# Order of the sync queue's DMAs in the opening phase: up/gate chunk fetch, split-weight write-back and load of the second half of the activations

A Trainium2 kernel in raw Bass, reviewed for correctness before it was run.

## The reference

~~~python
import numpy as np
import jax
import jax.numpy as jnp
def _softmax(x, axis=-1):
    return jax.nn.softmax(x, axis=axis)
def _gelu(x):
    return jax.nn.gelu(x, approximate=True)
def _silu(x):
    return jax.nn.silu(x)
def _sigmoid(x):
    return jax.nn.sigmoid(x)
def _layernorm(x, axis=-1, eps=1e-05):
    m = jnp.mean(x, axis=axis, keepdims=True)
    v = jnp.var(x, axis=axis, keepdims=True)
    return (x - m) / jnp.sqrt(v + eps)
def _scatter_add(tgt, idx, src, axis=0):
    return tgt.at[idx].add(src)
def _segment_sum(src, seg, n):
    return jax.ops.segment_sum(src, seg, n)
kernel_name = 'mk_macaron_d1_jaxref_r4_623bad'
def setup_inputs(seed: int=0):
    np.random.seed(seed)
    _w = jnp.asarray
    def _L0_attn_setup():
        import jax, jax.numpy as jnp
        import numpy as np
        from jax import lax
        HIDDEN = 512
        INTER = 1024
        NHEADS = 64
        HEADDIM = INTER // NHEADS
        STATE = 128
        NGROUPS = 1
        CONVK = 4
        CHUNK = 64
        CONV_DIM = INTER + 2 * NGROUPS * STATE
        EPS = 1e-05
        DT_MIN, DT_MAX = (0.0, 100.0)
        def _segsum(x):
            l = x.shape[-1]
            xx = jnp.broadcast_to(x[..., None], x.shape + (l,))
            m1 = jnp.tril(jnp.ones((l, l), bool), -1)
            s = jnp.cumsum(jnp.where(m1, xx, 0.0), axis=-2)
            m2 = jnp.tril(jnp.ones((l, l), bool), 0)
            return jnp.where(m2, s, -jnp.inf)
        key = jax.random.key(seed)
        ks = jax.random.split(key, 4)
        B, S = (1, 1024)
        std = 0.02
        return {'hidden_states': jax.random.normal(ks[0], (B, S, HIDDEN), jnp.float32), 'in_proj_w': jax.random.normal(ks[1], (INTER + CONV_DIM + NHEADS, HIDDEN), jnp.float32) * std, 'conv_w': jax.random.normal(ks[2], (CONV_DIM, 1, CONVK), jnp.float32) * std, 'conv_b': jnp.zeros((CONV_DIM,), jnp.float32), 'dt_bias': jnp.ones((NHEADS,), jnp.float32), 'A_log': jnp.log(jnp.arange(1, NHEADS + 1, dtype=jnp.float32)), 'D': jnp.ones((NHEADS,), jnp.float32), 'norm_w': jnp.ones((INTER,), jnp.float32), 'out_proj_w': jax.random.normal(ks[3], (HIDDEN, INTER), jnp.float32) * std}
    _L0_attn_in = _L0_attn_setup()
    def _L0_ffn_setup():
        import jax, jax.numpy as jnp
        import numpy as np
        HIDDEN = 512
        INTER = 2048
        SCALE = 64.0
        def fwht(x):
            orig_shape = x.shape
            n = orig_shape[-1]
            x = x.reshape(-1, n)
            h = 1
            while h < n:
                x = x.reshape(-1, n // (2 * h), 2, h)
                a, b = (x[:, :, 0, :], x[:, :, 1, :])
                x = jnp.stack([a + b, a - b], axis=2).reshape(-1, n)
                h *= 2
            return (x / jnp.sqrt(jnp.asarray(n, x.dtype))).reshape(orig_shape)
        key = jax.random.key(seed)
        ks = jax.random.split(key, 8)
        inp = jax.random.normal(ks[0], (4, 512, HIDDEN), dtype=jnp.float32)
        SU_ug = jnp.where(jax.random.bernoulli(ks[1], 0.5, (HIDDEN,)), 1.0, -1.0).astype(jnp.float32)
        SU_dp = jnp.where(jax.random.bernoulli(ks[2], 0.5, (INTER,)), 1.0, -1.0).astype(jnp.float32)
        Wscale_ug = jax.random.uniform(ks[3], (2 * INTER,), jnp.float32, 0.5, 1.5)
        Wscale_dp = jax.random.uniform(ks[4], (HIDDEN,), jnp.float32, 0.5, 1.5)
        W_up = jax.random.normal(ks[5], (INTER, HIDDEN), dtype=jnp.float32) * 0.02
        W_gate = jax.random.normal(ks[6], (INTER, HIDDEN), dtype=jnp.float32) * 0.02
        W_down = jax.random.normal(ks[7], (HIDDEN, INTER), dtype=jnp.float32) * 0.02
        return {'input': inp, 'SU_ug': SU_ug, 'SU_dp': SU_dp, 'Wscale_ug': Wscale_ug, 'Wscale_dp': Wscale_dp, 'W_up': W_up, 'W_gate': W_gate, 'W_down': W_down}
    _L0_ffn_in = _L0_ffn_setup()
    _d = {'L0_attn_hidden_states': _L0_attn_in['hidden_states'], 'L0_attn_in_proj_w': _L0_attn_in['in_proj_w'], 'L0_attn_conv_w': _L0_attn_in['conv_w'], 'L0_attn_conv_b': _L0_attn_in['conv_b'], 'L0_attn_dt_bias': _L0_attn_in['dt_bias'], 'L0_attn_A_log': _L0_attn_in['A_log'], 'L0_attn_D': _L0_attn_in['D'], 'L0_attn_norm_w': _L0_attn_in['norm_w'], 'L0_attn_out_proj_w': _L0_attn_in['out_proj_w'], 'L0_ffn_SU_ug': _L0_ffn_in['SU_ug'], 'L0_ffn_SU_dp': _L0_ffn_in['SU_dp'], 'L0_ffn_Wscale_ug': _L0_ffn_in['Wscale_ug'], 'L0_ffn_Wscale_dp': _L0_ffn_in['Wscale_dp'], 'L0_ffn_W_up': _L0_ffn_in['W_up'], 'L0_ffn_W_gate': _L0_ffn_in['W_gate'], 'L0_ffn_W_down': _L0_ffn_in['W_down']}
    _x0 = _d['L0_attn_hidden_states']
    _d['L0_attn_hidden_states'] = jax.random.normal(jax.random.fold_in(jax.random.key(seed), 1), (4, 512, 512), dtype=_x0.dtype)
    del _x0
    return _d
def reference(L0_attn_hidden_states, L0_attn_in_proj_w, L0_attn_conv_w, L0_attn_conv_b, L0_attn_dt_bias, L0_attn_A_log, L0_attn_D, L0_attn_norm_w, L0_attn_out_proj_w, L0_ffn_SU_ug, L0_ffn_SU_dp, L0_ffn_Wscale_ug, L0_ffn_Wscale_dp, L0_ffn_W_up, L0_ffn_W_gate, L0_ffn_W_down):
    def _L0_attn_ref(hidden_states, in_proj_w, conv_w, conv_b, dt_bias, A_log, D, norm_w, out_proj_w):
        import jax, jax.numpy as jnp
        import numpy as np
        from jax import lax
        HIDDEN = 512
        INTER = 1024
        NHEADS = 64
        HEADDIM = INTER // NHEADS
        STATE = 128
        NGROUPS = 1
        CONVK = 4
        CHUNK = 64
        CONV_DIM = INTER + 2 * NGROUPS * STATE
        EPS = 1e-05
        DT_MIN, DT_MAX = (0.0, 100.0)
        def _segsum(x):
            l = x.shape[-1]
            xx = jnp.broadcast_to(x[..., None], x.shape + (l,))
            m1 = jnp.tril(jnp.ones((l, l), bool), -1)
            s = jnp.cumsum(jnp.where(m1, xx, 0.0), axis=-2)
            m2 = jnp.tril(jnp.ones((l, l), bool), 0)
            return jnp.where(m2, s, -jnp.inf)
        Bsz, S, _ = hidden_states.shape
        proj = hidden_states @ in_proj_w.T
        gate, xBC, dt = jnp.split(proj, [INTER, INTER + CONV_DIM], axis=-1)
        xBC_t = xBC.transpose(0, 2, 1)
        xBC_t = lax.conv_general_dilated(xBC_t, conv_w, (1,), [(CONVK - 1, 0)], dimension_numbers=('NCH', 'OIH', 'NCH'), feature_group_count=CONV_DIM)
        xBC = jax.nn.silu((xBC_t + conv_b[None, :, None]).transpose(0, 2, 1))
        x, Bmat, Cmat = jnp.split(xBC, [INTER, INTER + NGROUPS * STATE], axis=-1)
        A = -jnp.exp(A_log.astype(jnp.float32))
        dt = jnp.clip(jax.nn.softplus(dt + dt_bias), DT_MIN, DT_MAX)
        x = x.reshape(Bsz, S, NHEADS, HEADDIM).astype(jnp.float32)
        Bmat = jnp.tile(Bmat.reshape(Bsz, S, NGROUPS, STATE).astype(jnp.float32), (1, 1, NHEADS // NGROUPS, 1))
        Cmat = jnp.tile(Cmat.reshape(Bsz, S, NGROUPS, STATE).astype(jnp.float32), (1, 1, NHEADS // NGROUPS, 1))
        pad = (CHUNK - S % CHUNK) % CHUNK
        D_res = D[..., None] * jnp.pad(x, ((0, 0), (0, pad), (0, 0), (0, 0)))
        x = x * dt[..., None]
        Adt = A * dt
        def chunk(t):
            t = jnp.pad(t, ((0, 0), (0, pad)) + ((0, 0),) * (t.ndim - 2))
            return t.reshape(t.shape[0], -1, CHUNK, *t.shape[2:])
        x_c, A_c, B_c, C_c = (chunk(x), chunk(Adt), chunk(Bmat), chunk(Cmat))
        A_c = A_c.transpose(0, 3, 1, 2)
        A_cum = jnp.cumsum(A_c, axis=-1)
        L = jnp.exp(_segsum(A_c))
        G = jnp.einsum('bclhn,bcshn->bclsh', C_c, B_c)
        M = G * L.transpose(0, 2, 3, 4, 1)
        Y_diag = jnp.einsum('bclsh,bcshp->bclhp', M, x_c)
        decay_states = jnp.exp(A_cum[..., -1:] - A_cum)
        B_decay = B_c * decay_states.transpose(0, 2, 3, 1)[..., None]
        states = jnp.einsum('bclhn,bclhp->bchpn', B_decay, x_c)
        states = jnp.concatenate([jnp.zeros_like(states[:, :1]), states], axis=1)
        decay_chunk = jnp.exp(_segsum(jnp.pad(A_cum[..., -1], ((0, 0), (0, 0), (1, 0)))))
        new_states = jnp.einsum('bhzj,bjhpn->bzhpn', decay_chunk, states)
        states = new_states[:, :-1]
        state_decay_out = jnp.exp(A_cum).transpose(0, 2, 3, 1)
        Y_off = jnp.einsum('bclhn,bchpn->bclhp', C_c, states) * state_decay_out[..., None]
        y = (Y_diag + Y_off).reshape(Bsz, -1, NHEADS, HEADDIM) + D_res
        y = y[:, :S].reshape(Bsz, S, INTER)
        y = y * jax.nn.silu(gate)
        var = jnp.mean(jnp.square(y), axis=-1, keepdims=True)
        y = y * lax.rsqrt(var + EPS) * norm_w
        return y @ out_proj_w.T
    def _L0_ffn_ref(input, SU_ug, SU_dp, Wscale_ug, Wscale_dp, W_up, W_gate, W_down):
        import jax, jax.numpy as jnp
        import numpy as np
        HIDDEN = 512
        INTER = 2048
        SCALE = 64.0
        def fwht(x):
            orig_shape = x.shape
            n = orig_shape[-1]
            x = x.reshape(-1, n)
            h = 1
            while h < n:
                x = x.reshape(-1, n // (2 * h), 2, h)
                a, b = (x[:, :, 0, :], x[:, :, 1, :])
                x = jnp.stack([a + b, a - b], axis=2).reshape(-1, n)
                h *= 2
            return (x / jnp.sqrt(jnp.asarray(n, x.dtype))).reshape(orig_shape)
        n = SU_ug.shape[0]
        x = input.reshape(-1, n)
        x = fwht(x * SU_ug) / SCALE
        x_up = x @ W_up.T * (Wscale_ug[:INTER] * SCALE)
        x_gate = x @ W_gate.T * (Wscale_ug[INTER:] * SCALE)
        x = jax.nn.silu(x_gate) * x_up
        x = fwht(x * SU_dp) / SCALE
        x = x @ W_down.T * (Wscale_dp * SCALE)
        return x.reshape(input.shape)
    x = L0_attn_hidden_states
    x = x + 0.5 * _L0_ffn_ref(_layernorm(x, axis=-1), L0_ffn_SU_ug, L0_ffn_SU_dp, L0_ffn_Wscale_ug, L0_ffn_Wscale_dp, L0_ffn_W_up, L0_ffn_W_gate, L0_ffn_W_down)
    x = x + _L0_attn_ref(_layernorm(x, axis=-1), L0_attn_in_proj_w, L0_attn_conv_w, L0_attn_conv_b, L0_attn_dt_bias, L0_attn_A_log, L0_attn_D, L0_attn_norm_w, L0_attn_out_proj_w)
    x = x + 0.5 * _L0_ffn_ref(_layernorm(x, axis=-1), L0_ffn_SU_ug, L0_ffn_SU_dp, L0_ffn_Wscale_ug, L0_ffn_Wscale_dp, L0_ffn_W_up, L0_ffn_W_gate, L0_ffn_W_down)
    return x
_drawn_inputs = setup_inputs
def setup_inputs(seed=0):
    import zlib
    import numpy as np
    out = dict(_drawn_inputs(seed))
    spreads = {'L0_attn_conv_b': (0.0, 0.1),
     'L0_attn_dt_bias': (1.0, 0.2),
     'L0_attn_D': (1.0, 0.2),
     'L0_attn_norm_w': (1.0, 0.2)}
    factors = {}
    for name, (base, spread) in spreads.items():
        noise = np.random.default_rng([zlib.crc32(name.encode()), seed]).standard_normal(out[name].shape)
        drawn = base * np.exp(spread * noise) if base else spread * noise
        out[name] = jnp.asarray(drawn.astype(out[name].dtype))
    for name, factor in factors.items():
        out[name] = (out[name] * factor).astype(out[name].dtype)
    return out
~~~

## The kernel before

This version passed the check below.

Parts that the change does not touch are left out, as marked.

~~~python
from contextlib import ExitStack
import math
import numpy as np
import concourse.bass as bass
from concourse import mybir
F32 = mybir.dt.float32
F32R = mybir.dt.float32r
ALU = mybir.AluOpType
ACT = mybir.ActivationFunctionType
P = 128
BATCH, SEQ, HID = 4, 512, 512
TOK = BATCH * SEQ
NT = TOK // P
KH = HID // P
FF = 2048
CH = 256
NC = FF // CH
FB = FF // P
TPG = 512 // P
INTER, STATE, HEADS, HDIM = 1024, 128, 64, 16
NB = INTER // P
HPB = P // HDIM
NIN = 2 * NB + 3
BI_B, BI_C, BI_DT = 2 * NB, 2 * NB + 1, 2 * NB + 2
NCK = SEQ // P
EPS = 1e-5
C_H, C_I4, C_I2, C_END = 0, P, 2 * P, 2 * P + HEADS
_c = np.cumsum([0, KH, FB, 1, 1, NB, 40, 10, NB, HID]).tolist()
P_SUG, P_SUD, P_ALOG, P_DTB, P_D, P_CW, P_CB, P_NW, P_WDP, P_END = _c
PASSES = ((0, 0), (0, 1), (1, 0))
# ... lines 31 to 48 left out
def program(nc, x, wug, wsc, wdn, win, wout, cst, par, out):
    ug_s = nc.dram_tensor("ug_split", [NC, P, 2 * KH * 2 * CH], F32, kind="Internal").ap()
    dn_s = nc.dram_tensor("dn_split", [NC, P, 2 * 2 * HID], F32, kind="Internal").ap()
    in_s = nc.dram_tensor("in_split", [NIN + 1, P, 2 * HID], F32, kind="Internal").ap()
    out_s = nc.dram_tensor("out_split", [NB, P, 2 * HID], F32, kind="Internal").ap()
    mid_s = nc.dram_tensor("down_half", [P, FB, HID], F32, kind="Internal").ap()
    cum_m = nc.dram_tensor("cum_move", [NB, 2 * HPB, SEQ], F32, kind="Internal").ap()
    cum_s = nc.dram_tensor("cum_stay", [2, SEQ // 64, HEADS, 64], F32, kind="Internal").ap()
    with ExitStack() as ctx:
        res = ctx.enter_context(nc.sbuf_tensor("res", [P, NT, HID], F32))
        cs = ctx.enter_context(nc.sbuf_tensor("cs", [P, C_END], F32))
        pr = ctx.enter_context(nc.sbuf_tensor("pr", [P, P_WDP], F32))
        sug = ctx.enter_context(nc.sbuf_tensor("sug", [P, KH], F32))
        sud = ctx.enter_context(nc.sbuf_tensor("sud", [P, FB], F32))
        acol = ctx.enter_context(nc.sbuf_tensor("acol", [P, 1], F32))
        i2r = ctx.enter_context(nc.sbuf_tensor("i2r", [P, HEADS], F32R))
        ones = ctx.enter_context(nc.sbuf_tensor("ones", [P, P], F32))
        xn = ctx.enter_context(nc.sbuf_tensor("xn", [P, TPG, HID], F32))
        with nc.sbuf_tensor("raw", [P, 2, KH, 2 * CH], F32) as raw:
            pass
        fxT = ctx.enter_context(nc.sbuf_tensor("fxT", [P, 2, KH, SEQ], F32R))
        with nc.sbuf_tensor("draw", [P, 2, 2, HID], F32) as draw:
            pass
        wi = [ctx.enter_context(nc.sbuf_tensor(f"wi{i}", [P, 2, KH, P], F32R)) for i in range(2)]
        with nc.sbuf_tensor("last", [P, 2, HID], F32) as last:
            pass
        with nc.sbuf_tensor("parts", [P, 3, 2, HID], F32R) as parts:
            pass
        wj = [ctx.enter_context(nc.sbuf_tensor(f"wj{i}", [P, 2, KH, P], F32R)) for i in range(3)]
        xT = ctx.enter_context(nc.sbuf_tensor("xT", [P, 2, KH, SEQ], F32R))
        sc = ctx.enter_context(nc.sbuf_tensor("sc", [P, NC, 4], F32))
        gate = ctx.enter_context(nc.semaphore("gate"))
        projected = ctx.enter_context(nc.semaphore("projected"))
        wi_full = [ctx.enter_context(nc.semaphore(f"wi_full{i}")) for i in range(2)]
        wj_full = [ctx.enter_context(nc.semaphore(f"wj_full{i}")) for i in range(3)]
        banks = [ctx.enter_context(nc.psum_tensor(f"bank{i}", [P, 512], F32)) for i in range(8)]
        s = dict(res=res, cs=cs, pr=pr, sug=sug, sud=sud, acol=acol, i2r=i2r, ones=ones, xn=xn, banks=banks, raw=raw, draw=draw,
                 last=last, parts=parts, fxT=fxT, wi=wi, wj=wj, xT=xT, sc=sc, gate=gate, projected=projected, wi_full=wi_full, wj_full=wj_full)
        begin(nc, s, x, wug, wsc, wdn, win, wout, cst, par, ug_s, dn_s, in_s, out_s, mid_s)
        mixer(nc, s, ug_s, dn_s, wsc, in_s, out_s, cum_m, cum_s, out)
def rsqrt(eng, ch, y, v, t, scale=1.0):
    I32 = mybir.dt.int32
    ch.step(eng.tensor_scalar(v, v, scale, EPS, ALU.mult, ALU.add))
    ch.step(eng.tensor_scalar(y.bitcast(I32), v.bitcast(I32), 1, None, ALU.arith_shift_right))
    ch.done(eng.tensor_scalar(v, v, -0.5, None, ALU.mult))
    ch.sync()
    ch.step(eng.tensor_scalar(y.bitcast(I32), y.bitcast(I32), -1.0, float(0x5F3759DF), ALU.mult, ALU.add))
    for i in range(4):
        if i == 2:
            yield
        ch.step(eng.tensor_tensor(t, y, y, ALU.mult))
        ch.step(eng.tensor_tensor(t, t, v, ALU.mult))
        ch.step(eng.scalar_tensor_tensor(y, t, 1.5, y, ALU.add, ALU.mult))
def normalize(dve, st, mv, xn, tiles, ch, free):
    for i, t in enumerate(tiles):
        ch.done(dve.bn_stats(st[:, i, :], t))
    yield
    yield from roots(dve, st, mv, ch)
    yield
    mean, var, d, rstd = (mv[:, i, :] for i in range(4))
    for i, t in enumerate(tiles):
        sem = free(i)
        dve.tensor_scalar(xn[:, i, :], t, mean[:, i:i + 1], rstd[:, i:i + 1], ALU.subtract, ALU.mult).then_inc(sem, 1)
def roots(dve, st, mv, ch):
    ch.sync()
    mean, var, d, rstd = (mv[:, i, :] for i in range(4))
    ch.done(dve.tensor_tensor(mean, st[:, :, 1], st[:, :, 4], ALU.add))
    ch.done(dve.tensor_tensor(var, st[:, :, 2], st[:, :, 5], ALU.add))
    ch.step(dve.tensor_tensor(d, st[:, :, 1], st[:, :, 4], ALU.subtract))
    ch.done(dve.tensor_scalar(mean, mean, 0.5, None, ALU.mult))
    ch.step(dve.scalar_tensor_tensor(d, d, 0.25, d, ALU.mult, ALU.mult))
    ch.step(dve.scalar_tensor_tensor(var, var, 1.0 / HID, d, ALU.mult, ALU.add))
    yield from rsqrt(dve, ch, rstd, var, d)
def begin(nc, s, x, wug, wsc, wdn, win, wout, cst, par, ug_s, dn_s, in_s, out_s, mid_s):
    res, cs, pr, banks, xn, sug, sud, raw, draw, last, parts, fxT, wi, wj, sc = (
        s[n] for n in "res cs pr banks xn sug sud raw draw last parts fxT wi wj sc".split())
    s_g0, s_wi, s_wj, s_in = s["gate"], s["wi_full"], s["wj_full"], s["projected"]
    UNITS = 2 * NC
    PQ = P // FB
    turns = {}
    for key in ([("ug", 0, k) for k in range(KH)] + [("x", 0, t) for t in range(TPG)] + [("x", 1, t) for t in range(TPG)]
                + [("ug", 1, 0), ("dn", 0, 0), ("ug", 1, 1), ("dn", 0, 1), ("ug", 1, 2), ("ug", 1, 3)]):
        turns[key] = len(turns)
    for n in range(2, UNITS - 2):
        for key in (("dn", n // 2, n % 2), ("ug", n // 2 + 1, 2 * (n % 2)), ("ug", n // 2 + 1, 2 * (n % 2) + 1)):
            turns[key] = len(turns)
    for key in [("dn", NC - 1, 0), ("dn", NC - 1, 1)] + [("x", c, t) for c in (2, 3) for t in range(TPG)]:
        turns[key] = len(turns)
    halves, holder, freed = {}, {}, {}
    for n in range(2, UNITS - 1):
        for i, key in enumerate((("dn", n // 2, n % 2), ("ug", n // 2 + 1, 2 * (n % 2)), ("ug", n // 2 + 1, 2 * (n % 2) + 1))
                                if n < UNITS - 2 else (("dn", NC - 1, 0), ("dn", NC - 1, 1))):
            freed[key] = holder.get(i)
            holder[i] = key
            halves[key] = (len(halves), i, n)
    with ExitStack() as ctx:
        def sb(name, shape, dt=F32):
            return ctx.enter_context(nc.sbuf_tensor(f"b_{name}", shape, dt))
        def sem(name):
            return ctx.enter_context(nc.semaphore(f"b_{name}"))
        xT = [s["xT"], sb("xT1", [P, 2, KH, SEQ], F32R)]
        turned = xT + [fxT, xT[0]]
        wu = [sb(f"wu{i}", [P, 2, KH, 2 * CH], F32R) for i in range(2)]
        wd = [sb(f"wd{i}", [P, 2, 2, HID], F32R) for i in range(2)]
        sil, hf = sb("sil", [P, 2, SEQ]), sb("hf", [P, 2, SEQ])
        hb = sb("hb", [P, 2, 2, 2, SEQ], F32R)
        t1 = sb("t1", [P, KH, 2 * CH])
        mraw = sb("mraw", [P, 2, HID])
        Hr = sb("Hr", [P, P], F32R)
        msp = sb("msp", [P, 2, 2, HID], F32R)
        wdp, eight, H16 = sb("wdp", [P, HID]), sb("eight", [P, PQ]), sb("H16", [P, P])
        st, mv = sb("st", [P, 2 * TPG, 6]), sb("mv", [P, 4, 2 * TPG])
        s_par, s_c, s_ex, s_x0, s_x1, s_x, s_sc = (sem(n) for n in "par c ex x0 x1 x sc".split())
        s_g, s_gv, s_gc, s_gp, s_gw, s_gs = (sem(n) for n in "g gv gc gp gw gs".split())
        s_gl = [sem(f"gl{i}") for i in range(FB)]
        s_tm, s_th, s_tl, s_b0, s_fb, s_us, s_ds = (sem(n) for n in "tm th tl b0 fb us ds".split())
        s_fr, s_dr, s_mr, s_ms = ([sem(f"{n}{i}") for i in range(2)] for n in ("fr", "dr", "mr", "ms"))
        s_mhi, s_mlo, s_mlv, s_own, s_mv, s_row = (sem(n) for n in "mhi mlo mlv own mv row".split())
        s_ph, s_pl = sem("ph"), sem("pl")
        s_u, s_sil, s_h, s_hi, s_lo, s_d, s_acc = (sem(n) for n in "u sil h hi lo d acc".split())
        U, D, T = banks[0:4], banks[4:8], banks[6:8]
        H, I = cs[:, C_H:C_H + P], cs[:, C_I4:C_I4 + P]
        def ck(c):
            return slice(c * P, (c + 1) * P)
        def group_tile(i):
            if i < 8:
                return res[:, 2 * TPG + i, :]
            if i < 12:
                return draw[:, (i - 8) // 2, i % 2, :]
            return (mraw if i < 14 else last)[:, i % 2, :]
        def by_vector(i):
            return i >= 8 and i % 2 == 0
        def copies(i):
            return len([n for n in range(i) if not by_vector(n)])
        def scaled_before(i):
            return len([n for n in range(i) if by_vector(n)])
        def turn_bank(key):
            i = turns[key]
            return U[i % 4] if i < 8 else U[key[2]] if key[:2] == ("x", 3) else T[i % 2]
        def untransformed(key):
            kind, c, k = key
            return (raw if kind == "ug" else draw)[:, c % 2, k, :]
        def halves_of(n):
            return [key for key, at in halves.items() if at[2] == n]
        def down_bank(n, t):
            return D[t] if n < UNITS - 1 else D[t % 3]
        def unit_turns(n):
            c, g = n // 2, n % 2
            if n == 0:
                return (), (("x", 1, 0), ("x", 1, 1)), (("x", 1, 2), ("x", 1, 3)), ()
            if n == 1:
                return (), (("ug", 1, 0), ("dn", 0, 0)), (("ug", 1, 1), ("dn", 0, 1)), (("ug", 1, 2), ("ug", 1, 3))
            if n == UNITS - 2:
                return (("dn", c, 0),), (("dn", c, 1),), (("x", 2, 0), ("x", 2, 1)), (("x", 2, 2), ("x", 2, 3))
            if n == UNITS - 1:
                return (), (), (), ()
            return (("dn", c, g),), (("ug", c + 1, 2 * g),), (("ug", c + 1, 2 * g + 1),), ()
        def mixer_block(m):
            return (win, in_s, m) if m <= NIN else (wout, out_s, m - NIN - 1)
        def low_done(eng, m):
            if 0 <= m <= NIN:
                eng.wait_ge(s_mlo, m + 1)
            elif m > NIN:
                eng.wait_ge(s_mlv, m - NIN)
        block = ctx.enter_context(nc.Block())
        @block.sync
        def _(sp):
            def fetch(c):
                if c >= 4:
                    sp.wait_ge(s_pl, halves["ug", c - 2, KH - 1][0] + 1)
                elif c >= 2:
                    sp.wait_ge(s_tm, turns["ug", c - 2, KH - 1] + 1)
                sp.dma_start(raw[:, c % 2].rearrange("p k n -> p (k n)"), wug[c]).then_inc(s_fr[c % 2], 16)
            def fetch_down(c):
                if c >= 3:
                    sp.wait_ge(s_pl, halves["dn", c - 2, 1][0] + 1)
                elif c >= 2:
                    sp.wait_ge(s_tm, turns["dn", c - 2, 1] + 1)
                sp.dma_start(draw[:, c % 2], mid_s[:, 2 * c:2 * c + 2, :]).then_inc(s_dr[c % 2], 16)
            def keep_up(c):
                sp.wait_ge(s_tl, turns["ug", c, KH - 1] + 1)
                sp.dma_start(ug_s[c], wu[c % 2][:].rearrange("p h k n -> p (h k n)").bitcast(F32)).then_inc(s_us, 16)
            def keep_down(c):
                sp.wait_ge(s_tl, turns["dn", c, 1] + 1)
                sp.dma_start(dn_s[c], wd[c % 2][:].rearrange("p h k n -> p (h k n)").bitcast(F32)).then_inc(s_ds, 16)
            def load_block(m):
                src, _, at = mixer_block(m)
                low_done(sp, m - 2)
                sp.dma_start(mraw[:, m % 2], src[at]).then_inc(s_mr[m % 2], 16)
            def keep_block(m):
                _, dst, at = mixer_block(m)
                low_done(sp, m)
                sp.dma_start(dst[at], msp[:, m % 2].rearrange("p h n -> p (h n)").bitcast(F32)).then_inc(s_ms[m % 2], 16)
            def load_ahead():
                sp.wait_ge(s_pl, len(halves))
                sp.wait_ge(s_ms[0], 16 * (BI_DT // 2 + 1))
                for i, block_at in enumerate((BI_DT, BI_B)):
                    sp.dma_start(wi[i][:].rearrange("p h k n -> p (h k n)").bitcast(F32), in_s[block_at]).then_inc(s_wi[i], 16)
                sp.wait_ge(s_tm, turns["dn", NC - 1, 1] + 1)
                sp.wait_ge(s_us, 16)
                src = ug_s[0].rearrange("p (k n) -> p k n", n=2 * CH)
                for i, kind in enumerate((0, 2, 1)):
                    sp.dma_start(wj[i][:].rearrange("p h k m -> p (h k) m").bitcast(F32), src[:, :, ck(kind)]).then_inc(s_wj[i], 16)
            xt = x.rearrange("(t p) n -> p t n", p=P)
            sp.dma_start(cs[:, 0:C_I2], cst[:, 0:C_I2]).then_inc(s_par, 16)
            sp.dma_start(cs[:, C_I2:C_END], cst[:, 5 * P:5 * P + HEADS]).then_inc(s_par, 16)
            sp.dma_start(pr[:], par[:, 0:P_WDP]).then_inc(s_par, 16)
            sp.dma_start(wdp[:], par[:, P_WDP:P_END]).then_inc(s_par, 16)
            def load_group(i):
                sp.dma_start(group_tile(i), wdn[PQ * i:PQ * (i + 1)].rearrange("i (a n) -> (i a) n", a=FB)).then_inc(s_gl[i], 16)
            fetch(0)
            load_group(0)
            load_group(1)
            sp.dma_start(res[:, 0:TPG, :], xt[:, 0:TPG, :]).then_inc(s_x0, 16)
            load_group(2)
            load_group(3)
            sp.dma_start(res[:, TPG:2 * TPG, :], xt[:, TPG:2 * TPG, :]).then_inc(s_x1, 16)
            sp.wait_ge(s_x0, 16)
            for i in range(4, 12):
                load_group(i)
            fetch(1)
            for i in range(12, FB):
                load_group(i)
            sp.dma_start(sc[:], wsc.rearrange("c p n -> p c n")).then_inc(s_sc, 16)
            for i in range(FB):
                if i < 4:
                    sp.wait_ge(s_gp, i + 1)
                elif by_vector(i):
                    sp.wait_ge(s_gv, scaled_before(i) + 1)
                else:
                    sp.wait_ge(s_gw, copies(i) - 3)
                sp.dma_start(mid_s[PQ * i:PQ * (i + 1)].rearrange("i a n -> (i a) n"), group_tile(i)).then_inc(s_gs, 16)
                if i == 4:
                    fetch(2)
                if i == 8:
                    keep_up(0)
            sp.wait_ge(s_gs, 16 * FB)
            fetch_down(0)
            fetch_down(1)
            sp.dma_start(res[:, 2 * TPG:NT, :], xt[:, 2 * TPG:NT, :]).then_inc(s_x, 16)
            fetch(3)
            keep_down(0)
            fetch_down(2)
            keep_up(1)
            for c in range(1, NC):
                m = 4 * (c - 1)
                load_block(m)
                load_block(m + 1)
                for i in range(2):
                    keep_block(m + i)
                    load_block(m + 2 + i)
                if c == NC - 1:
                    load_ahead()
                keep_block(m + 2)
                if c + 3 < NC:
                    fetch(c + 3)
                keep_down(c)
                if c + 2 < NC:
                    fetch_down(c + 2)
                keep_block(m + 3)
                if c + 1 < NC:
                    keep_up(c + 1)
            sp.wait_ge(s_x, 16)
            sp.wait_ge(s_us, 16 * NC)
            sp.wait_ge(s_ds, 16 * NC)
            for i in range(2):
                sp.wait_ge(s_ms[i], 32 * (NC - 1))
        @block.gpsimd
        def _(pool):
            def butterflies(c, second):
                r = raw[:, c % 2]
                if not second:
                    pool.wait_ge(s_fr[c % 2], 16 * (c // 2 + 1))
                    wait(pool, s_fb, 4 * (c - 1))
                    for n, op in enumerate((ALU.add, ALU.subtract)):
                        pool.tensor_tensor(t1[:, n::2, :], r[:, 0::2, :], r[:, 1::2, :], op).then_inc(s_fb, 1)
                else:
                    pool.wait_ge(s_fb, 4 * (c - 1) + 2)
                    for n, op in enumerate((ALU.add, ALU.subtract)):
                        pool.tensor_tensor(r[:, 2 * n:2 * n + 2, :], t1[:, 0:2, :], t1[:, 2:4, :], op).then_inc(s_fb, 1)
            def low_block(m):
                if m <= NIN:
                    pool.wait_ge(s_mhi, m + 1)
                    pool.tensor_tensor(msp[:, m % 2, 1, :], mraw[:, m % 2, :], msp[:, m % 2, 0, :].bitcast(F32),
                                       ALU.subtract).then_inc(s_mlo, 1)
            def low_half(key):
                n, slot, _ = halves[key]
                pool.wait_ge(s_ph, n + 1)
                pool.tensor_tensor(parts[:, slot, 1, :], untransformed(key), parts[:, slot, 0, :].bitcast(F32),
                                   ALU.subtract).then_inc(s_pl, 1)
            pool.wait_ge(s_par, 64)
            for i in range(4):
                if i == 2:
                    pool.wait_ge(s_mv, 1)
                pool.wait_ge(s_gc, i + 1)
                pool.tensor_tensor(group_tile(i), group_tile(i), wdp[:], ALU.mult).then_inc(s_gp, 1)
            pool.wait_ge(s_gw, FB // 2)
            butterflies(1, False)
            butterflies(1, True)
            for c in range(NC):
                if c + 2 < NC:
                    butterflies(c + 2, False)
                for g in range(2):
                    if g and c + 2 < NC:
                        butterflies(c + 2, True)
                    for key in halves_of(2 * c + g + 1):
                        low_half(key)
                    if c:
                        low_block(4 * (c - 1) + 2 * g)
                        low_block(4 * (c - 1) + 2 * g + 1)
        @block.tensor
        def _(pe):
            def group_free(i):
                if by_vector(i):
                    pe.wait_ge(s_gv, scaled_before(i) + 1)
                else:
                    pe.wait_ge(s_gc, copies(i) + 1)
            def group(i):
                pe.wait_ge(s_gl[i], 16)
                if i >= 4:
                    group_free(i - 4)
                pe.matmul(banks[4 + i % 4][:], H16[:], group_tile(i), start=True, stop=True).then_inc(s_g, 1)
            def turn(key, after=0):
                kind, c, k = key
                i = turns[key]
                if 1 < after and key[:2] != ("x", 3):
                    pe.wait_ge(s_acc, TPG * (after - 1))
                if key[:2] == ("x", 3):
                    pe.wait_ge(*((s_sil, 2 * UNITS - 1 + k) if k < 2 else (s_h, 2 * UNITS - 3 + k)))
                elif i >= 10:
                    pe.wait_ge(s_tl, i - 1)
                elif i >= 8:
                    group_free(FB - 10 + i)
                elif i >= 4:
                    pe.wait_ge(s_tl, i - 3)
                to = turn_bank(key)
                if kind == "x":
                    pe.wait_ge(s_row, TPG * c + k + 1)
                    for n in range(KH):
                        ins = pe.transpose(to[:, ck(n)], xn[:, k, ck(n)], I)
                elif key in halves:
                    n, slot, _ = halves[key]
                    pe.wait_ge(s_pl, n + 1)
                    for h in range(2):
                        ins = pe.matmul(to[:], Hr[:], parts[:, slot, h, :], start=(h == 0), stop=(h == 1))
                elif kind == "ug":
                    pe.wait_ge(*((s_fb, 4 * c) if c else (s_b0, 4)))
                    ins = pe.matmul(to[:], H, raw[:, c % 2, k, :], start=True, stop=True)
                else:
                    pe.wait_ge(s_dr[c % 2], 16 * (c // 2 + 1))
                    ins = pe.matmul(to[:], H, draw[:, c % 2, k, :], start=True, stop=True)
                ins.then_inc(s_tm, 1)
            def up(n, j):
                c, g = n // 2, n % 2
                if j == 0:
                    if n < 2:
                        pe.wait_ge(s_tl, turns["x", g, TPG - 1] + 1)
                    pe.wait_ge(s_tl, turns["ug", c, KH - 1] + 1)
                wait(pe, s_sil if j < 2 else s_h, 2 * n - 1 + j % 2)
                for k in range(KH):
                    for i, (a, b) in enumerate(PASSES):
                        ins = pe.matmul(U[j][:], wu[c % 2][:, a, k, ck(j)], xT[g][:, b, k, :],
                                        start=(k == 0 and i == 0), stop=(k == KH - 1 and i == 2))
                ins.then_inc(s_u, 1)
            def turned_until(n):
                return turns["x", 2, TPG - 1] + 1 if n >= UNITS - 2 else max(turns[key] for keys in unit_turns(n + 1) for key in keys) + 1
            def gate_ahead():
                pe.wait_ge(s_tl, turns["x", 2, TPG - 1] + 1)
                pe.wait_ge(s_acc, TPG * (UNITS - 1))
                pe.wait_ge(s_wj[0], 16)
                for k in range(KH):
                    for i, (a, b) in enumerate(PASSES):
                        ins = pe.matmul(T[1][:], wj[0][:, a, k, :], fxT[:, b, k, :], start=(k == 0 and i == 0), stop=(k == KH - 1 and i == 2))
                ins.then_inc(s_g0, 1)
            def project_ahead():
                pe.wait_ge(s_tl, turns["x", 3, TPG - 1] + 1)
                pe.wait_ge(s_wi[0], 16)
                for k in range(KH):
                    for i, (a, b) in enumerate(PASSES):
                        ins = pe.matmul(U[0][:], wi[0][:, a, k, :], xT[0][:, b, k, :], start=(k == 0 and i == 0), stop=(k == KH - 1 and i == 2))
                ins.then_inc(s_in, 1)
            def down(n, ts=range(TPG)):
                c = n // 2
                pe.wait_ge(s_tl, turns["dn", c, 1] + 1)
                pe.wait_ge(s_lo, 2 * n + 2)
                for t in ts:
                    if n < UNITS - 1:
                        wait(pe, s_acc, TPG * (n - 1) + t + 1)
                    else:
                        pe.wait_ge(s_acc, TPG * n + max(0, t - 2))
                    if t > 1:
                        pe.wait_ge(s_tl, turned_until(n))
                    for j in range(2):
                        for i, (a, b) in enumerate(PASSES):
                            ins = pe.matmul(down_bank(n, t)[:], hb[:, n % 2, a, j, ck(t)], wd[c % 2][:, b, j, :],
                                            start=(j == 0 and i == 0), stop=(j == 1 and i == 2))
                    ins.then_inc(s_d, 1)
            pe.wait_ge(s_par, 64)
            pe.wait_ge(s_c, 8)
            group(0)
            group(1)
            for k in range(KH):
                turn(("ug", 0, k))
            for i in range(2, 8):
                group(i)
            for t in range(TPG):
                turn(("x", 0, t))
            group(8)
            group(9)
            for n in range(UNITS):
                for j, keys in enumerate(unit_turns(n)):
                    up(n, j)
                    if n == 0 and j < 2:
                        for i in range(10 + 3 * j, 13 + 3 * j):
                            group(i)
                    for key in keys:
                        turn(key, n)
                    if n == UNITS - 1 and j == 0:
                        down(n - 1)
                if 0 < n < UNITS - 1:
                    down(n - 1)
            gate_ahead()
            for t in range(0, TPG, 2):
                turn(("x", 3, t))
                turn(("x", 3, t + 1))
                down(UNITS - 1, (t, t + 1))
            project_ahead()
        @block.scalar
        def _(act):
            def group(i):
                act.wait_ge(s_g, i + 1)
                act.copy(group_tile(i), banks[4 + i % 4][:]).then_inc(s_gc, 1)
            def turn(key):
                kind, c, k = key
                act.wait_ge(s_tm, turns[key] + 1)
                frm = turn_bank(key)[:]
                if kind == "x":
                    ins = act.copy(turned[c][:, 0, :, ck(k)], frm.rearrange("p (k n) -> p k n", k=KH))
                elif kind == "ug":
                    if k == 0:
                        wait(act, s_us, 16 * (c - 1))
                    ins = act.activation(wu[c % 2][:, 0, k, :], frm, ACT.Copy, scale=sug[:, k:k + 1])
                else:
                    if k == 0:
                        wait(act, s_ds, 16 * (c - 1))
                    ins = act.activation(wd[c % 2][:, 0, k, :], frm, ACT.Copy, scale=sud[:, 2 * c + k:2 * c + k + 1])
                ins.then_inc(s_th, 1)
            def rows(c, ts=range(TPG)):
# ... lines 497 to 499 left out
                for t in ts:
                    at = TPG * (0, 1, 1, 0)[c] + t
                    act.activation(xn[:, t, :], res[:, TPG * (0, 1, 2, 0)[c] + t, :], ACT.Identity,
                                   bias=mv[:, 1, at:at + 1], scale=mv[:, 3, at:at + 1]).then_inc(s_row, 1)
            def silu(n, j):
# ... lines 505 to 580 left out
        def _(dve):
# ... lines 582 to 605 left out
            def stats(first, count, tile):
                at = slice(first, first + count)
                return normalize(dve, st[:, at], mv[:, :, at], None, [res[:, tile + t, :] for t in range(count)], own, None)
            def bias(first, count):
                at = slice(first, first + count)
# ... lines 611 to 622 left out
            def add(n, ts=range(TPG)):
                for t in ts:
                    dve.wait_ge(s_d, TPG * n + t + 1)
                    r = res[:, TPG * (n % 2) + t, :]
                    dve.tensor_tensor(r, down_bank(n, t)[:], r, ALU.add).then_inc(s_acc, 1)
            def low_block(m):
# ... lines 629 to 655 left out
            for t in range(TPG):
                own.done(dve.bn_stats(st[:, t, :], res[:, t, :]))
            run(roots(dve, st[:, 0:TPG], mv[:, :, 0:TPG], own))
            bias(0, TPG)
# ... lines 660 to 665 left out
            for t in range(TPG, 2 * TPG):
                own.done(dve.bn_stats(st[:, t, :], res[:, t, :]))
            run(roots(dve, st[:, TPG:2 * TPG], mv[:, :, TPG:2 * TPG], own))
            bias(TPG, TPG)
# ... lines 670 to 677 left out
            for n in range(UNITS - 1):
# ... lines 679 to 698 left out
                if n == UNITS - 4:
                    dve.wait_ge(s_x, 16)
                    next(third)
                if n == UNITS - 3:
# ... lines 703 to 707 left out
            for t in range(TPG):
                add(n - 1, (t,))
                dve.wait_ge(s_acc, TPG * (n - 1) + t + 1)
                own.done(dve.bn_stats(st[:, t, :], res[:, t, :]))
            run(roots(dve, st[:, 0:TPG], mv[:, :, 0:TPG], own))
            bias(0, TPG)
# ... lines 714 to 724 left out
def mixer(nc, s, ug_s, dn_s, wsc, in_s, out_s, cum_m, cum_s, out):
    res, cs, pr, banks, ones, acol, i2r, xn, xT, fxT, win, wj, sc = (
        s[n] for n in "res cs pr banks ones acol i2r xn xT fxT wi wj sc".split())
    s_g, s_wi, s_wj, s_in = s["gate"], s["wi_full"], s["wj_full"], s["projected"]
    LCONV = 2 + NB
    LGATE = 1 + NB
    QL = 64
    NK = SEQ // QL
    NS = NK - 1
    NPC = SEQ // P
    QUADS = HPB // 2
    ROWS = 2 * HPB + 2 * NK
    NEVER = float(2 ** 80)
    HALF = P // 2
    NPAIR = NB // 2
    ITEMS = BATCH + 2
    order = [BI_DT, BI_B, BI_C] + [i for b in range(NB) for i in (NB + b, b)]
    with ExitStack() as ctx:
        def sb(name, shape, dt=F32):
            return ctx.enter_context(nc.sbuf_tensor(f"m_{name}", shape, dt))
        def sem(name):
            return ctx.enter_context(nc.semaphore(f"ms_{name}"))
# ... lines 747 to 760 left out
        L = sb("L", [P, 2, 4, SEQ])
# ... lines 762 to 779 left out
        PB, A, Y, X, S, F = banks[0], banks[1], banks[2], banks[3], banks[4:6], banks[6:8]
        O = S[0]
        I = cs[:, C_I4:C_I4 + P]
# ... lines 783 to 810 left out
        def tiles(q):
            q = q if q < BATCH else beside(q)
            return [res[:, TPG * q + i, :] for i in range(TPG)]
        def kind_of(n):
            return (0, 2, 1, 3)[n % 4]
# ... lines 816 to 827 left out
        def _(sp):
# ... lines 829 to 876 left out
            for q in range(ITEMS):
# ... lines 878 to 919 left out
                if q >= 2:
                    g = beside(q)
                    for t in range(TPG):
                        sp.wait_ge(s_acc, TPG * (NC * (q + 1) - 1) + t + 1)
                        sp.dma_start(out[g * SEQ + t * P:g * SEQ + (t + 1) * P], res[:, TPG * g + t, :]).then_inc(s_out, 16)
            sp.wait_ge(s_out, 16 * TPG * BATCH)
        @block.tensor
# ... lines 927 to 1469 left out
        def _(dve):
# ... lines 1471 to 1493 left out
            def add_down(at, t):
                r = res[:, TPG * beside(at // NC) + t, :]
                dve.wait_ge(s_d, TPG * at + t + 1)
                frm = end_bank(t) if at == NC * ITEMS - 1 else F[t % 2]
# ... lines 1498 to 1830 left out
def kernel(**inputs):
    import concourse.bacc as _bacc
    from concourse.bass_utils import run_bass_kernel_spmd as _run
    I = {k.split("_", 1)[1]: np.asarray(v) for k, v in inputs.items()}
# ... lines 1835 to 1837 left out
    def rows(wT):
        K, N = wT.shape
# ... lines 1840 to 1853 left out
    cst = np.concatenate([had, np.tile(eye, (1, 4)), np.tile(np.eye(HEADS, dtype=f), (2, 1))], 1)
    par = np.concatenate([
        cols(I["ffn_SU_ug"]), cols(I["ffn_SU_dp"]),
        np.tile(I["attn_A_log"], 2)[:, None], np.tile(I["attn_dt_bias"], 2)[:, None],
# ... lines 1858 to 1863 left out
    args = [nc.dram_tensor(k, v.shape, F32, kind="ExternalInput").ap() for k, v in arrays.items()]
    args.append(nc.dram_tensor("out", (TOK, HID), F32, kind="ExternalOutput").ap())
# ... lines 1866 to 1869 left out
~~~

## The change

The change reorders what the SP queue issues around the store of the scaled down-projection groups. The loop over the 16 group stores now runs without interruption, then `fetch(2)` is issued, and the first down-weight chunks come back as soon as `mid_s` is complete. The write-back `keep_up(0)` moves behind those reads. The 2 MiB load of `res[:, 2 * TPG:NT, :]`, which is not needed until late in the phase, goes to the end of this stretch, so the transfers the next units wait for come first.

~~~diff
--- before.py
+++ after.py
@@ -277,20 +277,18 @@
                     sp.wait_ge(s_gv, scaled_before(i) + 1)
                 else:
                     sp.wait_ge(s_gw, copies(i) - 3)
                 sp.dma_start(mid_s[PQ * i:PQ * (i + 1)].rearrange("i a n -> (i a) n"), group_tile(i)).then_inc(s_gs, 16)
-                if i == 4:
-                    fetch(2)
-                if i == 8:
-                    keep_up(0)
+            fetch(2)
             sp.wait_ge(s_gs, 16 * FB)
             fetch_down(0)
             fetch_down(1)
-            sp.dma_start(res[:, 2 * TPG:NT, :], xt[:, 2 * TPG:NT, :]).then_inc(s_x, 16)
+            keep_up(0)
             fetch(3)
             keep_down(0)
             fetch_down(2)
             keep_up(1)
+            sp.dma_start(res[:, 2 * TPG:NT, :], xt[:, 2 * TPG:NT, :]).then_inc(s_x, 16)
             for c in range(1, NC):
                 m = 4 * (c - 1)
                 load_block(m)
                 load_block(m + 1)
~~~

## The check

The check is the build for the chip, then a run in the instruction-level simulator with its race detector on. The run must end, and the outputs must be finite and agree with the reference within bounds. The ways it can end:

A. it passes
B. a data race: two accesses to the same memory (SBUF, PSUM or DRAM) that nothing orders, a PSUM bank conflict among them
C. a semaphore race: a wait that different increments can meet, or an increment or clear that is not ordered with a wait and can change what the wait sees
D. deadlock or hang: instructions wait on each other for ever, whether the build finds the cycle, the simulator stops, or the run times out
E. NaN or inf turns up in an output or on the way
F. wrong values: finite, but they differ from the reference by more than the check allows
G. a read of memory that was never written or still holds another tile's data, or an access out of bounds
H. the build refuses the kernel: no space, an operand or instruction that the hardware rules do not allow, or a check of the builder such as low-precision accumulation
I. the chip stops the program with an error

## The review, before the run

Only SP's program order changes. No engine's waits or increments are edited, so the risks are a lost ordering edge, a new wait cycle, or a cumulative semaphore whose increments arrive in another order.

**Load into `res[:, 8:16]` (least trusted place).** These slots hold groups 0–7 (`return res[:, 2 * TPG + i, :]`) until they are stored. The load still follows `sp.wait_ge(s_gs, 16 * FB)`, which is 256 and covers all 16 stores. Each store followed the last in-place write of its tile, through `s_gp`, `s_gv` or `s_gw`. The first reader shown is DVE at `n == UNITS - 4`, unit 12, behind `dve.wait_ge(s_x, 16)`. ACT's `rows(2)` uses the `mv` values produced after that wait. `add` in this phase writes only `res[:, TPG * (n % 2) + t, :]`, tiles 0–7. SP still waits for `s_x` at the end of the block.

**Can the load be issued before unit 12?** In front of it stand `fetch(3)` (`s_tm` ≥ 18), `keep_down(0)` (`s_tl` ≥ 16), `fetch_down(2)` (`s_tm` ≥ 16) and `keep_up(1)` (`s_tl` ≥ 18). The turn numbers are ug0 0–3, x0 4–7, x1 8–11 and the unit-1 turns 12–17. All of these finish around unit 1 and none needs `s_x`. There is no cycle.

**`fetch(2)` after the store loop.** It overwrites `raw[:, 0]` and still waits for `s_tm` ≥ 4, the four chunk-0 matmuls of `turn`. Its consumer is Pool's `butterflies(2, False)` with `s_fr[0]` ≥ 32. Pool first passes `pool.wait_ge(s_gw, FB // 2)` and `butterflies(1)`. The store loop needs groups up to 15. PE runs the last of these, groups 10 to 15, in unit 0, after `up(0, 0)` and `up(0, 1)`, from loads already queued. Chunk 2 is first turned in unit 2. The first entry in `halves` is `("dn", 1, 0)`, which needs `fetch_down(1)`. That fetch already stood behind `s_gs` ≥ 256, so waiting for the groups adds no new kind of dependency there.

**`keep_up(0)` after the two `fetch_down`s.** It reads `wu[0]` after `s_tl` ≥ 4. The next writer of `wu[0]` is ACT's turn of chunk 2, behind `wait(act, s_us, 16 * (c - 1))`, that is 16. `keep_up(0)` is issued before `fetch(3)`, and its own wait is met before `up(0, 0)` can start. Nothing SP blocks on before it needs chunk 2.

**Counts.** `s_us` still receives `keep_up(0)` before `keep_up(1)`, so the 16 meant for chunk 0 remains first, including in `load_ahead`. Overlap of successive `keep_up`s on one semaphore and queue already existed: no wait separated 0 from 1, or 1 from 2, and the earlier version passed. `s_fr[0]` goes 16, 32 with `fetch(0)` complete before `fetch(2)`. `s_dr[0]` and `s_dr[1]` are separate. Totals `16 * NC`, `16 * FB` and `s_x` = 16 are unchanged.

**Aliased memory.** `last` (groups 14 and 15) has the same 4 KiB as `parts` slot 0. Slot 0 is first written for `("dn", 1, 0)`, whose data come from `fetch_down(1)`, after `s_gs`. `draw` (groups 8–11) is refilled only after `s_gs`, and `mraw` (12, 13) by `load_block` later still. `raw` sits under `fxT`, which is filled in the last units.

**Edges lost by moving the waits.** Stores 5–15 no longer follow `s_tm` ≥ 4, stores 9–15 no longer follow `s_tl` ≥ 4, and the `fetch_down`s no longer follow `s_tl` ≥ 4. Each store has its own wait on its tile's producer. The `fetch_down`s overwrite only memory covered by `s_gs`. PE takes its own `s_tl` waits in `up`.

**DRAM.** `mid_s` is read after all 16 stores. `ug_s[0]` is read in `load_ahead` after `s_us` ≥ 16. `x` is only read.

**Shapes and numerics.** Every DMA keeps its source, destination and size, and no arithmetic changes. Only timing should move.

Chances: A 95%, B 1.5%, C 1%, D 1.5%, E 0.2%, F 0.3%, G 0.3%, H 0.1%, I 0.1%.

Forecast: A.

## The result

The version failed with a semaphore race.

~~~text
SemaphoreRace: Activation (I-2332) waits for semaphore $141 b_us >= 16, which can be met by SP (I-116) (incremented it to 16) and also by SP (I-124) (incremented it to 32): on hardware the wait may pass after either.
~~~

## The repair

A later version passed the same check. Against the failing version:

~~~diff
--- before.py
+++ after.py
@@ -280,18 +280,19 @@
                 sp.dma_start(mid_s[PQ * i:PQ * (i + 1)].rearrange("i a n -> (i a) n"), group_tile(i)).then_inc(s_gs, 16)
             fetch(2)
             sp.wait_ge(s_gs, 16 * FB)
             fetch_down(0)
             fetch_down(1)
             keep_up(0)
             fetch(3)
             keep_down(0)
             fetch_down(2)
+            sp.wait_ge(s_us, 16)
             keep_up(1)
             sp.dma_start(res[:, 2 * TPG:NT, :], xt[:, 2 * TPG:NT, :]).then_inc(s_x, 16)
             for c in range(1, NC):
                 m = 4 * (c - 1)
                 load_block(m)
                 load_block(m + 1)
                 for i in range(2):
                     keep_block(m + i)
                     load_block(m + 2 + i)
~~~

## Why

**The fault.** `b_us` is one cumulative semaphore for all write-backs of split up/gate chunks. Each `keep_up(c)` adds 16. Before ACT writes chunk c into `wu[c % 2]`, it runs `wait(act, s_us, 16 * (c - 1))`. A threshold of 16 means c = 2: ACT must not overwrite `wu[0]` until `keep_up(0)` has finished reading it. That meaning holds only if `keep_up(0)` is complete before `keep_up(1)` can add anything.

In the failing version SP issues this sequence:

- `keep_up(0)`
- `fetch(3)`, after `s_tm` ≥ 18
- `keep_down(0)`, after `s_tl` ≥ 16
- `fetch_down(2)`, after `s_tm` ≥ 16
- `keep_up(1)`, after `s_tl` ≥ 18

These waits concern the turns of chunk 1 and of the first down chunk. Those turns use `fetch(1)` and `fetch_down(0)`, both issued before `keep_up(0)`. So nothing SP has observed by the time it issues `keep_up(1)` says that `keep_up(0)` has finished.

ACT does not hold `keep_up(1)` back either. `s_tl` ≥ 18 is met by the turn of `("ug", 1, 3)`, which stands before chunk 2's turn in ACT's order. Either write-back may therefore supply the increments for ≥ 16, as the message says.

The numbers fit. Counting one instruction per wait and one per DMA, I-116 as `keep_up(0)` puts `keep_up(1)` eight instructions later, at I-124.

**Why the earlier order passed.** There `keep_up(0)` was issued at `i == 8`. Stores 9 to 15 followed it on the SP queue, and SP then ran `sp.wait_ge(s_gs, 16 * FB)`. `fetch_down(0)` also followed it. PE waits for it through `s_dr` before the turns of the first down chunk, and SP waits for those turns before `keep_up(1)`.

If a fully completed later DMA on the queue implies that earlier ones there are complete, both chains place the end of `keep_up(0)` before `keep_up(1)`. The move put `keep_up(0)` behind all of these DMAs and lost both chains together. That the checker counts such queue order is an inference. It agrees with the earlier pass, but no run isolates it.

**The repair.** The one added line, `sp.wait_ge(s_us, 16)` before `keep_up(1)`, removes the fault. At that point only `keep_up(0)` has been issued on `s_us`, so the wait has a single possible source. After it, the step from 16 to 32 can come only once chunk 0 is written. ACT's wait then again means what it was written to mean.

This cures the ordering and does not merely silence the check. It adds no wait cycle, because SP waits for a DMA it has already issued. The repair contains no other changed line. The later place of the `res` load and of `fetch(2)` is kept in the passing version, so neither place is a fault by itself.

**Not settled.** Later pairs, such as `keep_up(1)` and `keep_up(2)`, pass without an explicit wait. The likely chain is `load_block`, queued after each `keep_up`, whose result `keep_block` waits for through `s_mlo`. Part of that chain is in lines left out. Whether returning `keep_up(0)` to a place before the `s_gs` wait would be enough with the rest of the new order is not run.

## On a chip

It could do harm: the Trainium skill's DMA page says that two DMAs in flight on one semaphore can fill the count together, so 16 may be reached while one engine still has part of `keep_up(0)` to do. By the code, ACT, once at chunk 2's turn, could then overwrite `wu[0]` under that read and `ug_s[0]`, the stored weights read back later, could be wrong with no error. The window looks narrow, since an engine would have to finish its shares of `fetch(3)`, `keep_down(0)`, `fetch_down(2)` and `keep_up(1)` before a slower one finishes its share of `keep_up(0)`; no run on a chip is shown.

## The review in hindsight

The review forecast A and gave C 1%. The wrong step is: "Overlap of successive `keep_up`s on one semaphore and queue already existed: no wait separated 0 from 1, or 1 from 2, and the earlier version passed." That no wait separated them holds for waits on `s_us` itself, not for others, and the earlier pass was taken as proof that the overlap was harmless.

The printed code gave reason to doubt this. In the earlier order stores 9 to 15 stood behind `keep_up(0)` and SP waited for all of them with `sp.wait_ge(s_gs, 16 * FB)`. `fetch_down(0)`, whose turns SP waits for before `keep_up(1)`, stood behind it as well. The list under "Edges lost by moving the waits" covered the waits that `fetch(2)` and `keep_up(0)` carried, but not the completions that had ordered `keep_up(0)` itself.

The line "`s_us` still receives `keep_up(0)` before `keep_up(1)`" repeats the gap: it takes issue order for completion order. Listing what SP had observed between the two issues would have shown nothing that depends on `keep_up(0)` or on a DMA queued behind it.

The checks of the `res` load and of the thresholds 16 and 18 stand; the repaired version keeps both and passes.

## What to carry to other kernels

When a DMA moves within a queue, look in both directions: at the waits it carried, and at the later completions that the check may have taken to show it was done. On a chip such a completion can be too little: the Trainium skill's DMA page says that completion is not first in, first out per issuing engine, and that a later DMA on few engines says nothing about an earlier one's other engines. For each cumulative DMA semaphore, check between every two increments whether the issuing engine has evidence that the first is complete before it starts the second; issue order alone is not that evidence. If there is none and any engine waits for the lower value, wait on the semaphore before the second issue, or use one semaphore per buffer in flight, as the Trainium skill's DMA page advises. A pass of the earlier order may rest on an edge that the new order lacks, perhaps through an unrelated semaphore.
